# A change to a kernel

A Trainium2 kernel in raw Bass. Each change is traced through the code before it is run; then its result is given, and at the end why.

## The inputs

From the reference program:

~~~python
kernel_name = 'mk_flamingo_gated_d2_seqx_r4_f7f0a2'
~~~

The reference program's inputs, by name, type and shape:

~~~text
x: float32 [8, 256, 256]
ctx_1024: float32 [8, 120, 256]
mask_Bx1x1xS2_ff0: float32 [8, 1, 1, 120]
g_xattn: float32 [2]
g_ffn: float32 [2]
L0_xattn_Wq: float32 [256, 256]
L0_xattn_bq: float32 [256]
L0_xattn_Wk: float32 [256, 256]
L0_xattn_bk: float32 [256]
L0_xattn_Wv: float32 [256, 256]
L0_xattn_bv: float32 [256]
L0_xattn_Wo: float32 [256, 256]
L0_xattn_bo: float32 [256]
L0_ffn_router_w: float32 [256, 8]
L0_ffn_w_gate: float32 [8, 256, 688]
L0_ffn_w_up: float32 [8, 256, 688]
L0_ffn_w_down: float32 [8, 688, 256]
L1_xattn_Wq: float32 [256, 256]
L1_xattn_bq: float32 [256]
L1_xattn_Wk: float32 [256, 256]
L1_xattn_bk: float32 [256]
L1_xattn_Wv: float32 [256, 256]
L1_xattn_bv: float32 [256]
L1_xattn_Wo: float32 [256, 256]
L1_xattn_bo: float32 [256]
L1_ffn_router_w: float32 [8, 256]
L1_ffn_w1_all: float32 [8, 256, 256]
L1_ffn_w2_all: float32 [8, 256, 256]
~~~

## The kernel

This version passes the check below. Parts that the changes do not touch are left out, as marked.

~~~python
from contextlib import ExitStack
import concourse.bass as bass
from concourse import mybir
F32 = mybir.dt.float32
BF16 = mybir.dt.bfloat16
I32 = mybir.dt.int32
U32 = mybir.dt.uint32
ALU = mybir.AluOpType
ACT = mybir.ActivationFunctionType
X = mybir.AxisListType.X
P = 128
NEG = -1000000000.0
def need(eng, sem, value):
    if not isinstance(value, int) or value > 0:
        eng.wait_ge(sem, value)
def apart(eng, passed, *waits):
    for sem, v in waits:
        need(eng, sem, v)
    if any(not isinstance(v, int) for _, v in waits):
        eng.sem_inc(passed, 1)
def flamingo_kernel(nc, x, ctx_rows, mask, g_xattn, g_ffn, attn_w, attn_b, router_w, experts, out):
    NB, S, D = x.shape
    K = ctx_rows.shape[1]
    H = 16
    DH = D // H
    HP = P // DH
    KT = D // P
    NT = NB * S // P
    QT = S // P
    NE = router_w[0].shape[1]
    TOPK = 2
    CH = 4 * K
    HID = [experts[0][0].shape[2], experts[1][0].shape[2]]
    KD = [-(-h // P) for h in HID]
    MAX_BLOCKS = (NT * P * TOPK + NE * (P - 1)) // P
    REGION = NT * P + P
    UPW = [2 * HID[0], HID[1]]
    EW = [KT * UPW[l] + KD[l] * D for l in range(2)]
    U3 = 3
    assert MAX_BLOCKS % U3 == 0 and QT == 2 and KT == 2
    xs_dram = nc.dram_tensor("xs_dram", [NE * REGION, D], F32, kind="Internal").ap()
    ys_dram = nc.dram_tensor("ys_dram", [MAX_BLOCKS * P, D], F32, kind="Internal").ap()
    es = ExitStack()
    with es:
        def sb(name, shape, dt=F32):
            return es.enter_context(nc.sbuf_tensor(name, shape, dt))
        def sem(name):
            return es.enter_context(nc.semaphore(name))
# ... lines 49 to 55 left out
        bv = sb("bv", [P, 2, D])
        bo = sb("bo", [P, 2, D])
        gates = sb("gates", [P, 4])
        tg = sb("tg", [P, 4])
        mask3 = sb("mask3", [P, NB, K], BF16)
        ctx_sb = sb("ctx_sb", [P, D])
        ctxT = sb("ctxT", [P, KT, K])
        kT = sb("kT", [P, KT, K])
        v_tmp = sb("v_tmp", [P, D])
        v_pad = sb("v_pad", [P, H, 4 * DH])
        xn1 = sb("xn1", [P, QT, D])
        xn1T = sb("xn1T", [P, KT, S])
        qT = sb("qT", [P, KT, S])
        pT = sb("pT", [P, 2, 4 * P])
        rsums = sb("rsums", [P, KT, 2, P])
        cT = sb("cT", [P, KT, P])
        xn2 = sb("xn2", [P, QT, D])
        share = sb("share", [P, 3968])
        s_sb = share[:, 0:2 * HP * K].rearrange("p (h n) -> p h n", h=2)
        kbd = share[:, 2 * HP * K:4 * HP * K].rearrange("p (m h k) -> p m h k", m=2, h=HP)
        xg = share[:, 0:768].rearrange("p (u d) -> p u d", u=U3)
        xgT = share[:, 768:1024].rearrange("p (k n) -> p k n", k=KT)
        act_sb = share[:, 1024:1712]
        h_sb = share[:, 1712:2400]
# ... lines 80 to 82 left out
        p_buf = w_all[:, (NE - 1) * EW[0]:(NE - 1) * EW[0] + 2 * H * K].rearrange("p (q n) -> p q n", q=2)
# ... lines 84 to 126 left out
        ident = sb("ident", [P, P])
# ... lines 128 to 137 left out
        ps = es.enter_context(nc.psum_tensor("ps", [P, 8, 512], F32))
# ... lines 139 to 147 left out
        D_ga = sem("results_gathered")
        D_out = [sem(f"out_stored{i}") for i in range(2)]
        C_g = sem("consts_pool")
        C_v = sem("consts_vector")
        C_a = sem("gates_ready")
        p_k, p_xnT, p_q, p_v, p_ctx = (sem(n) for n in ("k_psum", "xn1T_psum", "q_psum", "v_psum", "ctxT_psum"))
        p_s, p_t, p_pv, p_o = (sem(n) for n in ("scores_psum", "probsT_psum", "ctx_chunk_psum", "o_psum"))
        p_x2, p_lg, p_rk = (sem(n) for n in ("xn2T_psum", "logits_psum", "rank_psum"))
        a_k, a_xnT, a_q, a_ctx = (sem(n) for n in ("k_sb_ready", "xn1T_ready", "q_ready", "ctxT_ready"))
        a_t, a_exp, a_x2, a_lg = (sem(n) for n in ("probsT_ready", "exp_ready", "xn2T_ready", "logits_ready"))
        d_v, d_max, d_sub, d_c = (sem(n) for n in ("v_ready", "max_ready", "shifted_ready", "cT_ready"))
        d_o, d_res, d_st2, d_mv2, d_xn2 = (sem(n) for n in ("o_read", "residual_ready", "stats2_ready", "meanvar2_ready", "xn2_ready"))
        d_st1, d_mv1, d_xn1 = (sem(n) for n in ("stats1_ready", "meanvar1_ready", "xn1_ready"))
        d_r1, d_mask, d_rk, d_slot, d_cum = (sem(n) for n in ("route_step", "mask_ready", "rank_read", "slots_ready", "cum_ready"))
        d_r2 = sem("route2_step")
        d_keep = sem("batch_kept")
        d_f = sem("final_route_step")
        d_rs = sem("inverse_sums_ready")
        d_m = sem("mask_split_step")
        d_tm = sem("top_max_ready")
        d_comb, d_c1, d_yn = (sem(n) for n in ("combined", "combine_step", "gather_index_ready"))
        g_kbd, g_ve2, g_rs2, g_ve1, g_rs1, g_vp = (sem(n) for n in (
            "kbd_ready", "vareps2", "rstd2_ready", "vareps1", "rstd1_ready", "vpad_ready"))
        f_cnt = sem("count_psum")
        f_exp = sem("top_exp_ready")
        b_x, b_up, b_h, b_hT, b_y = (sem(n) for n in ("blkT_psum", "up_psum", "h_used", "hT_psum", "y_psum"))
        e_x, e_act, e_hT, e_hTv, e_y, e_h = (sem(n) for n in ("blkT_ready", "act_ready", "hT_ready_a", "hT_ready_v", "y_ready", "h_ready"))
# ... lines 175 to 177 left out
        NSMALL = 2 * 5 + 3
        def run_steps(eng, l, step):
            step(-1, False, True, True, False)
            step(0, True, True, True, False)
            step(1, True, True, True, True)
            with eng.Fori(2, NB - 2) as b:
                step(b, True, True, True, True)
            step(NB - 2, True, True, False, True)
            step(NB - 1, True, False, False, True)
            step(NB, False, False, False, True)
        def run_blocks(eng, l, step):
            for j in range(U3 + 1):
                step(j, j % U3, (j - 1) // U3, j == 0, False)
            with eng.Fori(1, (MAX_BLOCKS - U3) // U3) as i:
                for u in range(U3):
                    step(U3 * i + (1 + u), (1 + u) % U3, i, False, False)
            for j in (MAX_BLOCKS - 2, MAX_BLOCKS - 1):
                step(j, j % U3, (j - 1) // U3, False, j == MAX_BLOCKS - 1)
        UP = [[(0, 0, 344), (1, HID[0], 344), (2, 344, 344), (3, HID[0] + 344, 344)], [(0, 0, HID[1])]]
        DOWN = [[(c, min(P, HID[l] - c * P)) for c in range(KD[l])] for l in range(2)]
        @block.sync
        def _(sp):
            xv = x.rearrange("b (t p) d -> p (b t) d", p=P)
            def load_ctx(l, b):
                sp.dma_start(ctx_sb[0:K, :], ctx_rows[b % NB if isinstance(b, int) else b, :, :]).then_inc(L_ctx, 16)
            def load_att(l):
                for i in (1, 0, 2, 3):
                    sp.dma_start(w_att[:, i, :, :], attn_w[l][i].rearrange("(k p) n -> p k n", p=P)).then_inc(L_w, 16)
            sp.dma_start(x_sb[:, 0:2, :], xv[:, 0:2, :]).then_inc(L_x[0], 16)
            sp.dma_start(ctx_sb[0:K, :], ctx_rows[0, :, :]).then_inc(L_ctx, 16)
            load_att(0)
            for l in range(2):
                q_b, k_b, v_b, o_b = attn_b[l]
                sp.dma_start(bq[:, l, :], q_b).then_inc(L_small, 16)
                sp.dma_start(bk[:, l, :], k_b).then_inc(L_small, 16)
                sp.dma_start(bv[:, l, :], v_b.unsqueeze(0).to_broadcast([P, D])).then_inc(L_small, 16)
                sp.dma_start(bo[:, l, :], o_b.unsqueeze(0).to_broadcast([P, D])).then_inc(L_small, 16)
                sp.dma_start(wr[:, l, :, :], router_w[l].rearrange("(k p) n -> p k n", p=P)).then_inc(L_small, 16)
            sp.dma_start(mask_bc, mask.unsqueeze(0).to_broadcast([P, NB, K])).then_inc(L_small, 16)
            sp.dma_start(gates[:, 0:2], g_xattn.unsqueeze(0).to_broadcast([P, 2])).then_inc(L_small, 16)
            sp.dma_start(gates[:, 2:4], g_ffn.unsqueeze(0).to_broadcast([P, 2])).then_inc(L_small, 16)
            for i, (a, z) in enumerate(((2, 4), (4, 8), (8, 16))):
                sp.dma_start(x_sb[:, a:z, :], xv[:, a:z, :]).then_inc(L_x[i + 1], 16)
            for l in range(2):
                with sp.Fori(1, NB) as b:
                    sp.wait_ge(p_ctx, NB * l + b)
                    sp.dma_start(ctx_sb[0:K, :], ctx_rows[bass.ds(b, 1), :, :].rearrange("b k d -> (b k) d")).then_inc(L_ctx, 16)
                sp.wait_ge(p_ctx, NB * (l + 1))
                if l == 0:
                    sp.dma_start(ctx_sb[0:K, :], ctx_rows[0, :, :]).then_inc(L_ctx, 16)
                    sp.wait_ge(p_o, NT)
                    load_att(1)
                sp.wait_ge(D_sc, 16 * TOPK * NT * (l + 1))
                sp.wait_ge(D_pad, 16 * NE * (l + 1))
                sp.wait_ge(d_f, 16 + 22 * l)
                def load_block(j, u):
                    J = MAX_BLOCKS * l + j
                    if not (isinstance(j, int) and j < U3):
                        sp.wait_ge(b_x, J - U3 + 1)
                    row = sp.value_load(xrow_i[0:1, bass.ds(j, 1)], min_val=0, max_val=NE * REGION - P)
                    sp.dma_start(xg[:, u, :], xs_dram[bass.ds(row, P), :]).then_inc(L_xg[u], 16)
                def store_block(j, u):
                    J = MAX_BLOCKS * l + j
                    sp.wait_ge(e_y, J + 1)
                    sp.dma_start(ys_dram[bass.ds(j * P, P), :], y_sb[:, u, :]).then_inc(D_y[u], 16)
                for j in range(U3):
                    load_block(j, j)
                with sp.Fori(1, MAX_BLOCKS // U3) as i:
                    for u in range(U3):
                        load_block(U3 * i + u, u)
                        store_block(U3 * i + (u - U3), u)
                for j in range(MAX_BLOCKS - U3, MAX_BLOCKS):
                    store_block(j, j % U3)
            ov = out.rearrange("b (t p) d -> p b t d", p=P)
            for b in range(NB):
                sp.wait_ge(d_comb, NT + 2 * (b + 1))
                sp.dma_start(ov[:, b, :, :], x_sb[:, 2 * b:2 * b + 2, :]).then_inc(D_out[b % 2], 16)
            sp.wait_ge(D_out[0], 16 * NB // 2)
            sp.wait_ge(D_out[1], 16 * NB // 2)
        @block.gpsimd
        def _(g):
            g.memset(ident[:], 0.0).then_inc(C_g, 1)
            g.memset(hmask[:], 1.0).then_inc(C_g, 1)
            g.memset(tri[:], 1.0).then_inc(C_g, 1)
            g.memset(ones[:], 1.0).then_inc(C_g, 1)
            g.memset(lower[:], 1.0).then_inc(C_g, 1)
            g.memset(mhalf[:], -0.5).then_inc(C_g, 1)
            g.wait_ge(C_g, 6)
            g.affine_select(out=ident[:], in_=ident[:], compare_op=ALU.not_equal, fill=1.0, base=0,
                            pattern=[[-1, P]], channel_multiplier=1).then_inc(C_g, 1)
            g.affine_select(out=hmask[:], in_=hmask[:], compare_op=ALU.is_ge, fill=0.0, base=0,
                            pattern=[[-DH, HP]], channel_multiplier=1).then_inc(C_g, 1)
            g.wait_ge(C_g, 8)
            g.affine_select(out=hmask[:], in_=hmask[:], compare_op=ALU.is_ge, fill=0.0, base=DH - 1,
                            pattern=[[DH, HP]], channel_multiplier=-1).then_inc(C_g, 1)
            g.affine_select(out=tri[:], in_=tri[:], compare_op=ALU.is_ge, fill=0.0, base=-1,
                            pattern=[[1, P]], channel_multiplier=-1).then_inc(C_g, 1)
            g.affine_select(out=lower[:], in_=lower[:], compare_op=ALU.is_ge, fill=0.0, base=-1,
                            pattern=[[1, NE], [-1, NE]], channel_multiplier=0).then_inc(C_g, 1)
            def ramp(t, n, step, base, per):
                return g.iota(t, pattern=[[step, n]], base=base, channel_multiplier=per,
                              allow_small_or_imprecise_dtypes=True)
            ramp(iota8[:], NE, 1, 0, 0)
            ramp(eR[:], NE, REGION, 0, 0)
            ramp(padbase[:], NE, REGION, 0, 1)
            ramp(thr[:], NT, P, 0, 0).then_inc(C_g, 1)
            ramp(jrow[:], MAX_BLOCKS, 1, 0, 0).then_inc(C_g, 1)
            g.memset(v_pad[:], 0.0).then_inc(C_g, 1)
            g.wait_ge(C_g, 14)
            for s in range(2):
                g.memset(v_pad[:, s::2, (2 + s) * DH:(3 + s) * DH], 1.0).then_inc(C_g, 1)
            def rstd(mv, ve, out_, ready, s_ve, v_ve, s_out):
                g.tensor_scalar(ve, mv, 1e-5, None, ALU.add).then_inc(s_ve, 1)
                g.wait_ge(s_ve, v_ve)
                g.tensor_tensor(out_, ve, ready, ALU.pow).then_inc(s_out, 1)
            for l in range(2):
                def ln1_rstd(B):
                    apart(g, g_passed, (d_mv1, 2 * B + 2))
                    rstd(mv1[:, :, 1], ve1[:], rstd1[:], mhalf[:], g_ve1, B + 1, g_rs1)
                def gather(B):
                    apart(g, g_passed, (d_yn, B + 1))
                    for t in range(2):
                        for k in range(TOPK):
                            g.indirect_dma_start(yg[:, 0, t, k, :], None, ys_dram,
                                                 bass.IndirectOffsetOnAxis(ap=ynow[:, t, k:k + 1], axis=0)
                                                 ).then_inc(D_ga, 16)
                def ln2_rstd(U, qt):
                    apart(g, g_passed, (d_mv2, U + 1))
                    rstd(mv2[:, qt, 1:2], ve2[:, qt:qt + 1], rstd2[:, qt:qt + 1], mhalf[:, 0:1], g_ve2, U + 1, g_rs2)
# ... lines 307 to 311 left out
                def step(b, cur, nxt, nn, prev):
                    B = NB * l + b
                    if nxt:
                        g.wait_ge(a_k, B + 2)
                        if cur:
                            g.wait_ge(p_s, 4 * B + 4)
                        g.tensor_tensor(kbd, kT[:, :, :].unsqueeze(2).to_broadcast([P, KT, HP, K]),
                                        hmask[:, :].unsqueeze(1).unsqueeze(3).to_broadcast([P, KT, HP, K]),
                                        ALU.mult).then_inc(g_kbd, 1)
                    if cur:
                        ln2_rstd(2 * B, 0)
                    if nn and l == 1:
                        gather(b + 2)
                    if prev:
                        apart(g, g_passed, (d_slot, B))
                        for t in range(2):
                            for k in range(TOPK):
                                g.indirect_dma_start(xs_dram, bass.IndirectOffsetOnAxis(ap=slot_now[:, t, k:k + 1], axis=0),
                                                     xn1[:, t, :], None).then_inc(D_sc, 16)
                    if cur:
                        ln2_rstd(2 * B + 1, 1)
                    if nxt:
                        apart(g, g_passed, (d_v, B + 2), (p_pv, 8 * B + 8 if cur else 0))
                        for s in range(2):
                            i = g.tensor_copy(v_pad[0:K, s::2, s * DH:(s + 1) * DH],
                                              v_tmp[0:K, :].rearrange("p (g s d) -> p s g d", s=2, d=DH)[:, s, :, :])
                        i.then_inc(g_vp, 1)
                    if nn:
                        ln1_rstd(B + 2)
# ... lines 341 to 357 left out
        def _(a):
# ... lines 359 to 379 left out
            for l in range(2):
                def ctx_evac(B):
                    a.wait_ge(p_ctx, B + 1)
                    if not (isinstance(B, int) and B == 0):
                        a.wait_ge(p_v, B)
                    a.copy(ctxT[:, :, :], ps[:, 7, 0:KT * K].rearrange("p (k n) -> p k n", k=KT)).then_inc(a_ctx, 1)
                def t_evac(U, c):
                    a.wait_ge(p_t, 4 * U + c + 1)
                    need(a, p_pv, 4 * U + c - 1)
                    a.copy(pT[0:K, c % 2, :], ps[0:K, 4 + c % 2, :]).then_inc(a_t, 1)
                def exp(U, qt, h):
                    a.wait_ge(d_sub, 2 * U + h + 1)
                    need(a, p_t, 4 * U - 4)
                    a.activation(p_buf[:, qt, h * HP * K:(h + 1) * HP * K], s_sb[:, h, :], ACT.Exp).then_inc(a_exp, 1)
                def x2_evac(U):
                    a.wait_ge(p_x2, U + 1)
                    need(a, p_lg, U)
                    a.copy(xn2T[:, :, :], ps[:, 7, 0:KT * P].rearrange("p (k n) -> p k n", k=KT)).then_inc(a_x2, 1)
                def lg_evac(U, B, qt):
                    a.wait_ge(p_lg, U + 1)
                    need(a, d_mask, B)
                    a.copy(logits[:, qt, :], ps[:, 7, 0:NE]).then_inc(a_lg, 1)
                ctx_evac(NB * l)
                def step(b, cur, nxt, nn, prev):
                    B = NB * l + b
                    U = 2 * B
                    if cur:
                        t_evac(U, 0)
                        t_evac(U, 1)
                    if nxt:
                        a.wait_ge(p_k, B + 2)
                        need(a, g_kbd, B + 1)
                        for m in range(KT):
                            i = a.activation(kT[:, m, :], ps[:, 7, m * K:(m + 1) * K], ACT.Identity, bias=bk[:, l, m:m + 1])
                        i.then_inc(a_k, 1)
                    if cur:
                        t_evac(U, 2)
                    if nxt:
                        a.wait_ge(p_xnT, B + 2)
                        need(a, p_q, B + 1)
                        a.copy(xn1T[:, :, :], ps[:, 7, :].rearrange("p (k n) -> p k n", k=KT)).then_inc(a_xnT, 1)
                    if cur:
                        t_evac(U, 3)
                    if nxt:
                        a.wait_ge(p_q, B + 2)
                        need(a, p_s, 4 * B + 4)
                        for m in range(KT):
                            i = a.activation(qT[:, m, :], ps[:, 7, m * S:(m + 1) * S], ACT.Identity,
                                             bias=bq4[:, l, m:m + 1], scale=0.25)
                        i.then_inc(a_q, 1)
                    if cur:
                        exp(U + 1, 1, 1)
                    if prev:
                        x2_evac(U - 1)
                        lg_evac(U - 1, B - 1, 1)
                    if nxt:
                        exp(U + 2, 0, 0)
                    if cur:
                        t_evac(U + 1, 0)
                        t_evac(U + 1, 1)
                    if nxt:
                        exp(U + 2, 0, 1)
                    if cur:
                        t_evac(U + 1, 2)
                        x2_evac(U)
                        t_evac(U + 1, 3)
                        lg_evac(U, B, 0)
                    if nxt:
                        exp(U + 3, 1, 0)
                    if nn:
                        ctx_evac(B + 2)
                run_steps(a, l, step)
                if l == 0:
                    a.wait_ge(p_t, 4 * NT)
                    a.wait_ge(p_lg, NT)
                    load_experts(0, [NE - 1])
                a.wait_ge(d_f, 17 + 22 * l)
                a.activation(top8[:, :, :], top8[:, :, :], ACT.Exp).then_inc(f_exp, 1)
                def blk(j, u, i, first, last):
                    J = MAX_BLOCKS * l + j
# ... lines 460 to 471 left out
                    n = min(4, KD[l])
                    a.copy(hT[:, 0:n, :], ps[:, 4, 0:n * P].rearrange("p (c n) -> p c n", c=n)).then_inc(e_hT, 1)
                run_blocks(a, l, blk)
                if l == 0:
# ... lines 476 to 478 left out
        def _(v):
            v.memset(cumb[:], 0.0).then_inc(C_v, 1)
            v.wait_ge(L_small, 16 * NSMALL)
            v.tensor_scalar(mask_bc, mask_bc, NEG, None, ALU.mult).then_inc(C_v, 1)
            v.memset(mask3[:], 0.0).then_inc(C_v, 1)
            v.wait_ge(C_a, 2)
            for l in range(2):
                v.tensor_scalar(bo[:, l, :], bo[:, l, :], tg[:, l:l + 1], None, ALU.mult).then_inc(C_v, 1)
            v.wait_ge(C_v, 5)
            for part in range(3):
# ... lines 489 to 492 left out
                v.wait_ge(d_m, 3 * part + 3)
            v.wait_ge(C_g, 14)
            for l in range(2):
                F = 22 * l
                def ln1_stats(B, b, loaded=None):
                    if loaded is not None:
                        v.wait_ge(loaded, 16)
                    for t in range(2):
                        v.bn_stats(st1[:, t, :], x_sb[:, 2 * b + t, :] if isinstance(b, int) else
                                   x_sb[:, bass.ds(2 * b + t, 1), :]).then_inc(d_st1, 1)
                    for t in range(2):
                        apart(v, d_passed, (d_st1, 2 * B + t + 1))
                        v.bn_aggr(mv1[:, t, :], st1[:, t, :]).then_inc(d_mv1, 1)
                def ln1_apply(B, b):
                    v.wait_ge(g_rs1, B + 1)
                    v.wait_ge(d_mv1, 2 * B + 2)
                    need(v, p_xnT, B)
                    need(v, D_sc, 64 * (B - 2))
                    for t in range(2):
                        i = v.tensor_scalar(xn1[:, t:t + 1, :], x_sb[:, bass.ds(2 * b + t, 1), :], mv1[:, t, 0:1],
                                            rstd1[:, t:t + 1], ALU.subtract, ALU.mult)
                    i.then_inc(d_xn1, 1)
                def combine(B, b):
                    v.wait_ge(D_ga, 64 * (B + 1))
                    for k in range(TOPK):
                        for t in range(2):
                            if k:
                                v.wait_ge(d_c1, 2 * B + t + 1)
                            xt = x_sb[:, bass.ds(2 * b + t, 1), :]
                            v.scalar_tensor_tensor(
                                out=xt, in0=yg[:, 0, t, k:k + 1, :], scalar=wcomb[:, bass.ds(2 * b + t, 1), k:k + 1].rearrange("p a b -> p (a b)"),
                                in1=xt, op0=ALU.mult, op1=ALU.add).then_inc(d_comb if k else d_c1, 1)
                def next_index(B, b):
                    apart(v, d_passed, (D_ga, 64 * B))
                    v.tensor_copy(ynow[:, :, :], yslot[:, bass.ds(2 * b, 2), :]).then_inc(d_yn, 1)
                def shift(U, h):
                    v.wait_ge(p_s, 2 * U + h + 1)
                    sps = ps[:, 2 * h:2 * h + 2, 0:CH].rearrange("p c (h k) -> p c h k", h=4)
                    s4 = s_sb[:, h, :].rearrange("p (c h k) -> p c h k", c=2, h=4)
                    m4 = mx[:, h, :].rearrange("p (c h) -> p c h", c=2)
                    need(v, a_exp, 2 * U + h - 1)
                    v.tensor_reduce(m4, sps, X, ALU.max).then_inc(d_max, 1)
                    v.wait_ge(d_max, 2 * U + h + 1)
                    v.tensor_tensor(s4, sps, m4.unsqueeze(3).to_broadcast([P, 2, 4, K]),
                                    ALU.subtract).then_inc(d_sub, 1)
                def divide(U):
                    v.wait_ge(p_pv, 4 * U + 4)
                    need(v, d_c, U)
                    both = ps[:, 6, :].rearrange("p (k g q) -> p k g q", k=KT, g=2)
                    for r0 in (0, 64):
                        v.reciprocal(rsums[r0:r0 + 32, :, :, :], both[r0 + 32:r0 + 64, :, :, :]).then_inc(d_rs, 1)
                    need(v, p_o, U)
                    v.wait_ge(d_rs, 2 * U + 2)
                    for g4 in range(4):
                        r0 = 64 * (g4 % 2)
                        i = v.tensor_tensor(cT[32 * g4:32 * g4 + 32, :, :], both[r0:r0 + 32, :, g4 // 2, :],
                                            rsums[r0:r0 + 32, :, g4 // 2, :], ALU.mult)
                    i.then_inc(d_c, 1)
                def residual(U, T, qt):
                    v.wait_ge(p_o, U + 1)
                    xt = x_sb[:, bass.ds(T, 1), :]
                    v.scalar_tensor_tensor(out=xt, in0=ps[:, 7, 0:D].unsqueeze(1), scalar=tg[:, l:l + 1], in1=xt,
                                           op0=ALU.mult, op1=ALU.add).then_inc(d_o, 1)
                    v.wait_ge(d_o, U + 1)
                    v.tensor_tensor(xt, xt, bo[:, l, :].unsqueeze(1), ALU.add).then_inc(d_res, 1)
                    apart(v, d_passed, (d_res, U + 1))
                    v.bn_stats(st2[:, qt, :], xt).then_inc(d_st2, 1)
                    apart(v, d_passed, (d_st2, U + 1))
                    v.bn_aggr(mv2[:, qt, :], st2[:, qt, :]).then_inc(d_mv2, 1)
                def keep(B, nxt):
                    if nxt:
                        v.wait_ge(p_xnT, B + 3)
                    need(v, D_sc, 64 * B)
                    v.wait_ge(d_xn2, 2 * B + 2)
                    v.tensor_copy(xn1[:, :, :], xn2[:, :, :]).then_inc(d_keep, 1)
                def ln2_apply(U, T, B, qt):
                    v.wait_ge(g_rs2, U + 1)
                    v.wait_ge(d_mv2, U + 1)
                    if qt == 0:
                        need(v, d_keep, B)
                    v.tensor_scalar(xn2[:, qt:qt + 1, :], x_sb[:, bass.ds(T, 1), :], mv2[:, qt, 0:1], rstd2[:, qt:qt + 1],
                                    ALU.subtract, ALU.mult).then_inc(d_xn2, 1)
                def route1(B, b):
                    apart(v, d_passed, (a_lg, 2 * B + 2))
# ... lines 577 to 586 left out
                    v.tensor_tensor(oh, iota8[:, :].unsqueeze(1).unsqueeze(1).to_broadcast([P, 2, TOPK, NE]),
                                    idxf[:, :, :].unsqueeze(3).to_broadcast([P, 2, TOPK, NE]), ALU.is_equal).then_inc(d_r1, 1)
                    v.wait_ge(d_r1, 7 * B + 7)
                    need(v, p_rk, B)
                    need(v, d_cum, 2 * B)
                    v.tensor_tensor(maskb[:, :, :], oh[:, :, 0, :], oh[:, :, 1, :], ALU.add).then_inc(d_mask, 1)
                def route2(B, b):
                    v.wait_ge(p_rk, B + 1)
                    v.tensor_tensor(rk[:, :, :], ps[:, 7, 0:2 * NE].rearrange("p (t e) -> p t e", t=2),
                                    eR[:, :].unsqueeze(1).to_broadcast([P, 2, NE]), ALU.add).then_inc(d_rk, 1)
                    v.wait_ge(d_rk, B + 1)
                    v.tensor_tensor(prod[:, :, :, :], onehot[:, bass.ds(2 * b, 2), :, :],
                                    rk[:, :, :].unsqueeze(2).to_broadcast([P, 2, TOPK, NE]), ALU.mult).then_inc(d_r2, 1)
                    v.tensor_tensor(cumb[:, :], cumb[:, :], maskb[:, 0, :], ALU.add).then_inc(d_cum, 1)
                    v.wait_ge(d_r2, 2 * B + 1)
                    v.tensor_reduce(slotf[:, bass.ds(2 * b, 2), :], prod[:, :, :, :], X, ALU.add).then_inc(d_r2, 1)
                    v.wait_ge(d_cum, 2 * B + 1)
                    v.tensor_tensor(cumb[:, :], cumb[:, :], maskb[:, 1, :], ALU.add).then_inc(d_cum, 1)
                    apart(v, d_passed, (d_r2, 2 * B + 2), (D_sc, 64 * B))
                    v.tensor_copy(slot_now[:, :, :], slotf[:, bass.ds(2 * b, 2), :]).then_inc(d_slot, 1)
                def value_bias(B):
                    v.wait_ge(p_v, B + 1)
                    need(v, g_vp, B)
                    v.tensor_tensor(v_tmp[0:K, :], ps[0:K, 7, 0:D], bv[0:K, l, :], ALU.add).then_inc(d_v, 1)
                if l == 1:
                    next_index(0, 0)
                    combine(0, 0)
                    v.wait_ge(d_comb, 2)
                ln1_stats(NB * l, 0, L_x[0] if l == 0 else None)
                ln1_apply(NB * l, 0)
                def step(b, cur, nxt, nn, prev):
                    B = NB * l + b
                    U = 2 * B
                    if nxt:
                        value_bias(B + 1)
                    if cur:
                        divide(U)
                    if nxt:
                        shift(U + 2, 0)
                    if prev:
                        route1(B - 1, b - 1)
                    if cur:
                        residual(U, 2 * b, 0)
                    if nxt:
                        shift(U + 2, 1)
                    if prev:
                        keep(B - 1, nxt)
                    if cur:
                        ln2_apply(U, 2 * b, B, 0)
                    if prev:
                        route2(B - 1, b - 1)
                    if nn and l == 1:
                        next_index(b + 2, b + 2)
                    if cur:
                        divide(U + 1)
                    if nxt:
                        shift(U + 3, 0)
                    if cur:
                        residual(U + 1, 2 * b + 1, 1)
                    if nxt:
                        shift(U + 3, 1)
                    if cur:
                        ln2_apply(U + 1, 2 * b + 1, B, 1)
                    if nn:
                        if l == 1:
                            combine(b + 2, b + 2)
                            apart(v, d_passed, (d_comb, 2 * (b + 2) + 2))
                        if l == 0 and not cur:
                            v.wait_ge(L_x[1], 16)
                        if l == 0 and cur and not prev:
                            v.wait_ge(L_x[2], 16)
                            v.wait_ge(L_x[3], 16)
                        ln1_stats(B + 2, b + 2)
                        ln1_apply(B + 2, b + 2)
# ... lines 661 to 666 left out
                v.wait_ge(d_f, F + 1)
                v.tensor_tensor(pad_i[:, :], cnt[:, :], padbase[:, :], ALU.add).then_inc(d_f, 1)
                c16 = cmpb[:, 0:NE * NT].rearrange("p (e t) -> p e t", e=NE)
                v.tensor_tensor(c16, cnt[:, :].unsqueeze(2).to_broadcast([P, NE, NT]),
                                thr[:, :].unsqueeze(1).to_broadcast([P, NE, NT]), ALU.is_gt).then_inc(d_f, 1)
                v.wait_ge(d_f, F + 3)
                v.tensor_reduce(nb[:, :], c16, X, ALU.add).then_inc(d_f, 1)
                v.wait_ge(d_f, F + 4)
                c8 = cmpb[:, 0:NE * NE].rearrange("p (e f) -> p e f", e=NE)
                v.tensor_tensor(c8, lower[:, :, :], bc(nb[:, :], NE), ALU.mult).then_inc(d_f, 1)
                v.wait_ge(d_f, F + 5)
                v.tensor_reduce(sbk[:, :], c8, X, ALU.add).then_inc(d_f, 1)
                v.wait_ge(d_f, F + 6)
                v.tensor_scalar(tot1[:, :], nb[:, NE - 1:NE], sbk[:, NE - 1:NE], -1.0, ALU.add, ALU.add).then_inc(d_f, 1)
                v.wait_ge(d_f, F + 7)
                v.tensor_scalar(jc[:, :], jrow[:, :], tot1[:, 0:1], None, ALU.min).then_inc(d_f, 1)
# ... lines 683 to 686 left out
                v.wait_ge(d_f, F + 9)
                v.tensor_reduce(be[:, :], cj, X, ALU.add).then_inc(d_f, 1)
                v.wait_ge(d_f, F + 10)
                v.tensor_tensor(cj, cj, bc(sbk[:, :], MAX_BLOCKS), ALU.mult).then_inc(d_f, 1)
                v.wait_ge(d_f, F + 11)
                v.tensor_reduce(sbx[:, :], cj, X, ALU.max).then_inc(d_f, 1)
                v.wait_ge(d_f, F + 12)
                v.tensor_tensor(jc[:, :], jc[:, :], sbx[:, :], ALU.subtract).then_inc(d_f, 1)
                v.wait_ge(d_f, F + 13)
                v.tensor_scalar(jc[:, :], jc[:, :], float(P), -float(REGION), ALU.mult, ALU.add).then_inc(d_f, 1)
                v.wait_ge(d_f, F + 14)
                v.scalar_tensor_tensor(out=xrow_i[:, :], in0=be[:, :], scalar=float(REGION), in1=jc[:, :],
                                       op0=ALU.mult, op1=ALU.add).then_inc(d_f, 1)
                v.tensor_scalar(woff_i[:, :], be[:, :], float(EW[l]), -float(EW[l]), ALU.mult, ALU.add).then_inc(d_f, 1)
                v.wait_ge(d_tm, l + 1)
                v.tensor_tensor(top8[:, :, :], top8[:, :, :], zsum[:, :].unsqueeze(2).to_broadcast([P, NT, 8]),
                                ALU.subtract).then_inc(d_f, 1)
                v.scalar_tensor_tensor(out=yoff[:, :], in0=sbk[:, :], scalar=float(P), in1=eR[:, :],
                                       op0=ALU.mult, op1=ALU.subtract).then_inc(d_f, 1)
                v.wait_ge(d_f, F + 18)
                c32 = cmpb[:, 0:NT * TOPK * NE].rearrange("p (n e) -> p n e", e=NE)
                v.tensor_tensor(c32, onehot[:, :, :, :].rearrange("p t k e -> p (t k) e"), bc(yoff[:, :], NT * TOPK),
                                ALU.mult).then_inc(d_f, 1)
                v.wait_ge(d_f, F + 19)
                v.tensor_reduce(yslot[:, :, :].rearrange("p t k -> p (t k)"), c32, X, ALU.add).then_inc(d_f, 1)
                v.wait_ge(d_f, F + 20)
                v.tensor_tensor(yslot[:, :, :], yslot[:, :, :], slotf[:, :, :], ALU.add).then_inc(d_f, 1)
                v.memset(cumb[:], 0.0).then_inc(d_f, 1)
                def blk(j, u, i, first, last):
                    J = MAX_BLOCKS * l + j
                    if first:
                        x_evac(J, j)
                    if l == 0:
                        for q in range(2):
# ... lines 721 to 723 left out
                            v.tensor_tensor(h_sb[:, 344 * q:344 * q + 344], act_sb[:, 344 * q:344 * q + 344],
                                            ps[:, 2 * q + 1, 0:344], ALU.mult).then_inc(e_h, 1)
                    else:
                        v.wait_ge(e_act, 2 * MAX_BLOCKS + j + 1)
                        v.wait_ge(b_hT, 2 * MAX_BLOCKS + j)
                        v.tensor_tensor(h_sb[:, 0:HID[1]], act_sb[:, 0:HID[1]], act_sb[:, 0:HID[1]], ALU.mult).then_inc(e_h, 1)
                    if not last:
                        x_evac(J + 1, j + 1)
# ... lines 732 to 741 left out
                def x_evac(J, j):
                    v.wait_ge(b_x, J + 1)
                    need(v, b_up, 4 * j if l == 0 else 4 * MAX_BLOCKS + j)
                    v.tensor_copy(xgT[:, :, :], ps[:, 7, 0:KT * P].rearrange("p (k n) -> p k n", k=KT)).then_inc(e_x, 1)
                def y_evac(J, u, i):
                    v.wait_ge(b_y, J + 1)
                    need(v, D_y[u], 16 * i + 16 * (MAX_BLOCKS // U3) * l)
                    v.tensor_copy(y_sb[:, u, :], ps[:, 6, 0:D]).then_inc(e_y, 1)
                v.wait_ge(f_exp, l + 1)
                e01 = top8[:, :, 0:TOPK]
                v.tensor_reduce(zsum[:, :], top8[:, :, :], X, ALU.add).then_inc(C_v, 1)
                v.tensor_tensor(wcomb[:, :, 0], top8[:, :, 0], top8[:, :, 1], ALU.add).then_inc(C_v, 1)
                v.wait_ge(C_v, 5 + 6 * l + 2)
                v.scalar_tensor_tensor(out=zsum[:, :], in0=zsum[:, :], scalar=1e-6 if l == 0 else 0.0, in1=wcomb[:, :, 0],
                                       op0=ALU.mult, op1=ALU.add).then_inc(C_v, 1)
                v.wait_ge(C_v, 5 + 6 * l + 3)
                v.reciprocal(zsum[:, :], zsum[:, :]).then_inc(C_v, 1)
                v.wait_ge(C_v, 5 + 6 * l + 4)
                v.tensor_scalar(zsum[:, :], zsum[:, :], tg[:, 2 + l:3 + l], None, ALU.mult).then_inc(C_v, 1)
                v.wait_ge(C_v, 5 + 6 * l + 5)
                v.tensor_tensor(wcomb[:, :, :], e01, zsum[:, :].unsqueeze(2).to_broadcast([P, NT, TOPK]), ALU.mult).then_inc(C_v, 1)
                v.wait_ge(C_v, 5 + 6 * l + 6)
                run_blocks(v, l, blk)
            with v.Fori(0, NB) as b:
                apart(v, d_passed, (D_ga, 64 * b + 64 * NB))
                v.tensor_copy(ynow[:, :, :], yslot[:, bass.ds(2 * b, 2), :]).then_inc(d_yn, 1)
                combine(b + NB, b)
        @block.tensor
        def _(t):
            t.wait_ge(C_g, 16)
            for l in range(2):
                def ctx_t(B):
                    t.wait_ge(L_ctx, 16 * (B + 1))
                    for k in range(KT):
                        i = t.transpose(ps[:, 7, k * K:(k + 1) * K], ctx_sb[0:K, k * P:(k + 1) * P], ident[0:K, 0:K])
                    i.then_inc(p_ctx, 1)
                def k_proj(B):
                    t.wait_ge(a_ctx, B + 1)
                    for m in range(KT):
                        for k in range(KT):
                            i = t.matmul(ps[:, 7, m * K:(m + 1) * K], w_att[:, 1, k, m * P:(m + 1) * P], ctxT[:, k, :],
                                         start=(k == 0), stop=(k == KT - 1))
                    i.then_inc(p_k, 1)
                def x_t(B):
                    t.wait_ge(d_xn1, B + 1)
                    t.wait_ge(a_k, B + 1)
                    for k in range(KT):
                        for q in range(QT):
                            i = t.transpose(ps[:, 7, k * S + q * P:k * S + (q + 1) * P], xn1[:, q, k * P:(k + 1) * P], ident[:, :])
                    i.then_inc(p_xnT, 1)
                def q_proj(B):
                    t.wait_ge(a_xnT, B + 1)
                    for m in range(KT):
                        for k in range(KT):
                            i = t.matmul(ps[:, 7, m * S:(m + 1) * S], w_att[:, 0, k, m * P:(m + 1) * P], xn1T[:, k, :],
                                         start=(k == 0), stop=(k == KT - 1))
                    i.then_inc(p_q, 1)
                def v_proj(B):
                    t.wait_ge(a_q, B + 1)
                    for k in range(KT):
                        i = t.matmul(ps[0:K, 7, 0:D], ctxT[:, k, :], w_att[:, 2, k, :], start=(k == 0), stop=(k == KT - 1))
                    i.then_inc(p_v, 1)
                def score(b, U, qt, c):
                    h = c // 2
                    if c % 2 == 0:
                        need(t, d_sub, 2 * U + h - 1)
                    if l == 0:
                        t.matmul(ps[:, c, 0:CH].rearrange("p (h k) -> p h k", h=4), ones[0:96, :],
                                 mask3[0:96, bass.ds(b, 1), :].to_broadcast([96, 4, K]), start=True, stop=False)
                    i = t.matmul(ps[:, c, 0:CH], qT[:, h, qt * P:(qt + 1) * P],
                                 kbd[:, h, 4 * (c % 2):4 * (c % 2) + 4, :], start=(l == 1), stop=True)
                    if c % 2 == 1:
                        i.then_inc(p_s, 1)
                def probs_t(U, qt, c):
                    if c % 2 == 0:
                        t.wait_ge(a_exp, 2 * U + c // 2 + 1)
                    need(t, a_t, 4 * U + c - 1)
                    for h in range(4):
                        i = t.transpose(ps[0:K, 4 + c % 2, h * P:(h + 1) * P],
                                        p_buf[:, qt, (4 * c + h) * K:(4 * c + h + 1) * K], ident[:, :])
                    i.then_inc(p_t, 1)
                def values(U, B, c):
                    t.wait_ge(a_t, 4 * U + c + 1)
                    if c == 0:
                        t.wait_ge(g_vp, B + 1)
                        need(t, d_c, U)
                    for h4 in range(4):
                        h = 4 * c + h4
                        g4 = (h % HP) // 2
                        col = 2 * (h // HP) + g4 // 2
                        i = t.matmul(ps[64 * (g4 % 2):64 * (g4 % 2) + 64, 6, col * P:(col + 1) * P], v_pad[0:K, h, :],
                                     pT[0:K, c % 2, h4 * P:(h4 + 1) * P], start=(h % 2 == 0), stop=(h % 2 == 1))
                    i.then_inc(p_pv, 1)
                def out_proj(U):
                    t.wait_ge(d_c, U + 1)
                    for k in range(KT):
                        i = t.matmul(ps[:, 7, 0:D], cT[:, k, :], w_att[:, 3, k, :], start=(k == 0), stop=(k == KT - 1))
                    i.then_inc(p_o, 1)
                def x2_t(U, qt):
                    t.wait_ge(d_xn2, U + 1)
                    for k in range(KT):
                        i = t.transpose(ps[:, 7, k * P:(k + 1) * P], xn2[:, qt, k * P:(k + 1) * P], ident[:, :])
                    i.then_inc(p_x2, 1)
                def route(U):
                    t.wait_ge(a_x2, U + 1)
                    for k in range(KT):
                        i = t.matmul(ps[:, 7, 0:NE], xn2T[:, k, :], wr[:, l, k, :], start=(k == 0), stop=(k == KT - 1))
                    i.then_inc(p_lg, 1)
                def ranks(B):
                    t.wait_ge(d_mask, B + 1)
                    need(t, d_cum, 2 * B)
                    t.matmul(ps[:, 7, 0:NE], tri[:, :], maskb[:, 0, :], start=True, stop=False)
                    t.matmul(ps[:, 7, 0:NE], ones[:, :], cumb[:, :], start=False, stop=True)
                    t.matmul(ps[:, 7, NE:2 * NE], tri[:, :], maskb[:, 1, :], start=True, stop=False)
                    t.matmul(ps[:, 7, NE:2 * NE], ones[:, :], maskb[:, 0, :], start=False, stop=False)
                    t.matmul(ps[:, 7, NE:2 * NE], ones[:, :], cumb[:, :], start=False, stop=True).then_inc(p_rk, 1)
# ... lines 858 to 863 left out
                def step(b, cur, nxt, nn, prev):
                    B = NB * l + b
                    U = 2 * B
# ... lines 867 to 874 left out
                    if nxt:
                        x_t(B + 1)
                    if cur:
                        values(U, B, 1)
                        probs_t(U, 0, 3)
                    if nxt:
                        q_proj(B + 1)
                    if cur:
                        values(U, B, 2)
                    if nxt:
                        v_proj(B + 1)
                    if cur:
                        values(U, B, 3)
                    if nxt:
                        t.wait_ge(g_kbd, B + 2)
                        t.wait_ge(a_q, B + 2)
                        score(b + 1, U + 2, 0, 0)
                    if prev:
                        if nxt:
                            t.wait_ge(d_v, B + 2)
                        x2_t(U - 1, 1)
                    if nxt:
                        score(b + 1, U + 2, 0, 1)
# ... lines 898 to 901 left out
                    if cur:
                        if prev:
                            t.wait_ge(a_lg, U)
                        else:
                            t.wait_ge(d_v, B + 2)
# ... lines 907 to 912 left out
                    if prev:
                        if cur:
                            t.wait_ge(d_o, U + 1)
                        else:
                            t.wait_ge(a_lg, U)
                        ranks(B - 1)
                    if cur:
                        values(U + 1, B, 0)
                        probs_t(U + 1, 1, 2)
                        if prev:
                            t.wait_ge(d_rk, B)
                        x2_t(U, 0)
                        values(U + 1, B, 1)
                        probs_t(U + 1, 1, 3)
                        values(U + 1, B, 2)
                        route(U)
                        values(U + 1, B, 3)
                    if nxt:
                        score(b + 1, U + 3, 1, 0)
                        score(b + 1, U + 3, 1, 1)
                        score(b + 1, U + 3, 1, 2)
                    if cur:
                        t.wait_ge(a_lg, U + 1)
                        out_proj(U + 1)
                    if nxt:
                        score(b + 1, U + 3, 1, 3)
                    if nn:
# ... lines 940 to 950 left out
                def block_t(j, u, i):
                    J = MAX_BLOCKS * l + j
                    t.wait_ge(L_xg[u], 16 * i + (16 + 16 * (MAX_BLOCKS // U3) * l))
                    need(t, e_x, J)
                    for k in range(KT):
                        i = t.transpose(ps[:, 7, k * P:(k + 1) * P], xg[:, u, k * P:(k + 1) * P], ident[:, :])
                    i.then_inc(b_x, 1)
                def up(j):
                    J = MAX_BLOCKS * l + j
# ... lines 960 to 983 left out
                def down(j):
                    J = MAX_BLOCKS * l + j
# ... lines 986 to 1005 left out
def kernel(**inputs):
# ... lines 1007 to 1011 left out
    def dram(name, a):
        a = np.ascontiguousarray(a)
        arrays[name] = a
        return nc.dram_tensor(name, a.shape, mybir.dt.from_np(a.dtype), kind="ExternalInput").ap()
    I = {k: np.asarray(v) for k, v in inputs.items()}
# ... lines 1017 to 1028 left out
    out = nc.dram_tensor("out", x.shape, F32, kind="ExternalOutput").ap()
# ... lines 1030 to 1034 left out
~~~

## The check

Each version is built for the chip and then run in the instruction-level simulator with its race detector on. The run must end, and the outputs must be finite and agree with the reference within bounds. A version can fail by a data race, a semaphore race, a deadlock, NaN or inf, wrong values, a read of memory that it has not written, or a refusal by the build. The simulator fills memory that was never written with NaN and refuses most reads of bytes that still belong to an earlier tile. The race detector takes semaphore waits and drains, with what follows from them, as order. Queue order serves between TensorE's matmuls and transposes, except in the row-tile case below; on another engine it does not order a compute instruction's write after an earlier compute instruction's read, whatever the distance. It also counts as data races, when nothing orders them, two engines on one PSUM bank and 32-partition quadrant, reads included; two matmuls from different row tiles of one tiling mode into one bank and quadrant; and two Pool instructions in which different Q7 cores both read or both write the same 16 partitions, the cores being counted from each operand's start partition. A wait on an engine's compute instruction covers its earlier compute instructions. Most reads of SBUF or PSUM bytes last written under another tensor's name are refused, padding included.

## Change 1, to the kernel above

~~~diff
--- before.py
+++ after.py
@@ -62,12 +62,15 @@
         ctxT = sb("ctxT", [P, KT, K])
         kT = sb("kT", [P, KT, K])
         v_tmp = sb("v_tmp", [P, D])
-        v_pad = sb("v_pad", [P, H, 4 * DH])
+        v_pad = sb("v_pad", [P, H, 2 * DH])
         xn1 = sb("xn1", [P, QT, D])
         xn1T = sb("xn1T", [P, KT, S])
         qT = sb("qT", [P, KT, S])
         pT = sb("pT", [P, 2, 4 * P])
-        rsums = sb("rsums", [P, KT, 2, P])
+        rT = sb("rT", [P, KT, P])
+        rsum = sb("rsum", [P, QT, H])
+        rinv = sb("rinv", [P, QT, H])
+        rinv16 = sb("rinv16", [P, H, DH])
         cT = sb("cT", [P, KT, P])
         xn2 = sb("xn2", [P, QT, D])
         share = sb("share", [P, 3968])
@@ -154,7 +157,7 @@
         p_s, p_t, p_pv, p_o = (sem(n) for n in ("scores_psum", "probsT_psum", "ctx_chunk_psum", "o_psum"))
         p_x2, p_lg, p_rk = (sem(n) for n in ("xn2T_psum", "logits_psum", "rank_psum"))
         a_k, a_xnT, a_q, a_ctx = (sem(n) for n in ("k_sb_ready", "xn1T_ready", "q_ready", "ctxT_ready"))
-        a_t, a_exp, a_x2, a_lg = (sem(n) for n in ("probsT_ready", "exp_ready", "xn2T_ready", "logits_ready"))
+        a_t, a_exp, a_rt, a_x2, a_lg = (sem(n) for n in ("probsT_ready", "exp_ready", "rinvT_ready", "xn2T_ready", "logits_ready"))
         d_v, d_max, d_sub, d_c = (sem(n) for n in ("v_ready", "max_ready", "shifted_ready", "cT_ready"))
         d_o, d_res, d_st2, d_mv2, d_xn2 = (sem(n) for n in ("o_read", "residual_ready", "stats2_ready", "meanvar2_ready", "xn2_ready"))
         d_st1, d_mv1, d_xn1 = (sem(n) for n in ("stats1_ready", "meanvar1_ready", "xn1_ready"))
@@ -162,7 +165,7 @@
         d_r2 = sem("route2_step")
         d_keep = sem("batch_kept")
         d_f = sem("final_route_step")
-        d_rs = sem("inverse_sums_ready")
+        d_sum, d_ri, a_re, p_rt = (sem(n) for n in ("sums_ready", "rinv_ready", "rinv_spread", "rinvT_psum"))
         d_m = sem("mask_split_step")
         d_tm = sem("top_max_ready")
         d_comb, d_c1, d_yn = (sem(n) for n in ("combined", "combine_step", "gather_index_ready"))
@@ -283,9 +286,6 @@
             ramp(thr[:], NT, P, 0, 0).then_inc(C_g, 1)
             ramp(jrow[:], MAX_BLOCKS, 1, 0, 0).then_inc(C_g, 1)
             g.memset(v_pad[:], 0.0).then_inc(C_g, 1)
-            g.wait_ge(C_g, 14)
-            for s in range(2):
-                g.memset(v_pad[:, s::2, (2 + s) * DH:(3 + s) * DH], 1.0).then_inc(C_g, 1)
             def rstd(mv, ve, out_, ready, s_ve, v_ve, s_out):
                 g.tensor_scalar(ve, mv, 1e-5, None, ALU.add).then_inc(s_ve, 1)
                 g.wait_ge(s_ve, v_ve)
@@ -399,6 +399,14 @@
                     a.wait_ge(p_lg, U + 1)
                     need(a, d_mask, B)
                     a.copy(logits[:, qt, :], ps[:, 7, 0:NE]).then_inc(a_lg, 1)
+                def spread(U, qt):
+                    a.wait_ge(d_ri, 2 * U + 2)
+                    need(a, p_rt, U)
+                    a.copy(rinv16[:, :, :], rinv[:, qt, :].unsqueeze(2).to_broadcast([P, H, DH])).then_inc(a_re, 1)
+                def rt_evac(U):
+                    a.wait_ge(p_rt, U + 1)
+                    need(a, d_c, U)
+                    a.copy(rT[:, :, :], ps[:, 6, KT * P:2 * KT * P].rearrange("p (k q) -> p k q", k=KT)).then_inc(a_rt, 1)
                 ctx_evac(NB * l)
                 def step(b, cur, nxt, nn, prev):
                     B = NB * l + b
@@ -406,6 +414,7 @@
                     if cur:
                         t_evac(U, 0)
                         t_evac(U, 1)
+                        spread(U, 0)
                     if nxt:
                         a.wait_ge(p_k, B + 2)
                         need(a, g_kbd, B + 1)
@@ -429,6 +438,7 @@
                         i.then_inc(a_q, 1)
                     if cur:
                         exp(U + 1, 1, 1)
+                        rt_evac(U)
                     if prev:
                         x2_evac(U - 1)
                         lg_evac(U - 1, B - 1, 1)
@@ -444,6 +454,8 @@
                         x2_evac(U)
                         t_evac(U + 1, 3)
                         lg_evac(U, B, 0)
+                        spread(U + 1, 1)
+                        rt_evac(U + 1)
                     if nxt:
                         exp(U + 3, 1, 0)
                     if nn:
@@ -535,19 +547,20 @@
                     v.wait_ge(d_max, 2 * U + h + 1)
                     v.tensor_tensor(s4, sps, m4.unsqueeze(3).to_broadcast([P, 2, 4, K]),
                                     ALU.subtract).then_inc(d_sub, 1)
+                def totals(U, qt, h):
+                    v.wait_ge(a_exp, 2 * U + h + 1)
+                    hs = slice(h * HP, (h + 1) * HP)
+                    v.tensor_reduce(rsum[:, qt, hs], p_buf[:, qt, h * HP * K:(h + 1) * HP * K]
+                                    .rearrange("p (h k) -> p h k", h=HP), X, ALU.add).then_inc(d_sum, 1)
+                    v.wait_ge(d_sum, 2 * U + h + 1)
+                    need(v, a_re, U - 1)
+                    v.reciprocal(rinv[:, qt, hs], rsum[:, qt, hs]).then_inc(d_ri, 1)
                 def divide(U):
                     v.wait_ge(p_pv, 4 * U + 4)
-                    need(v, d_c, U)
-                    both = ps[:, 6, :].rearrange("p (k g q) -> p k g q", k=KT, g=2)
-                    for r0 in (0, 64):
-                        v.reciprocal(rsums[r0:r0 + 32, :, :, :], both[r0 + 32:r0 + 64, :, :, :]).then_inc(d_rs, 1)
+                    v.wait_ge(a_rt, U + 1)
                     need(v, p_o, U)
-                    v.wait_ge(d_rs, 2 * U + 2)
-                    for g4 in range(4):
-                        r0 = 64 * (g4 % 2)
-                        i = v.tensor_tensor(cT[32 * g4:32 * g4 + 32, :, :], both[r0:r0 + 32, :, g4 // 2, :],
-                                            rsums[r0:r0 + 32, :, g4 // 2, :], ALU.mult)
-                    i.then_inc(d_c, 1)
+                    v.tensor_tensor(cT[:, :, :], ps[:, 6, 0:KT * P].rearrange("p (k q) -> p k q", k=KT), rT[:, :, :],
+                                    ALU.mult).then_inc(d_c, 1)
                 def residual(U, T, qt):
                     v.wait_ge(p_o, U + 1)
                     xt = x_sb[:, bass.ds(T, 1), :]
@@ -620,6 +633,7 @@
                     if nxt:
                         value_bias(B + 1)
                     if cur:
+                        totals(U + 1, 1, 1)
                         divide(U)
                     if nxt:
                         shift(U + 2, 0)
@@ -637,6 +651,9 @@
                         route2(B - 1, b - 1)
                     if nn and l == 1:
                         next_index(b + 2, b + 2)
+                    if nxt:
+                        totals(U + 2, 0, 0)
+                        totals(U + 2, 0, 1)
                     if cur:
                         divide(U + 1)
                     if nxt:
@@ -647,6 +664,8 @@
                         shift(U + 3, 1)
                     if cur:
                         ln2_apply(U + 1, 2 * b + 1, B, 1)
+                    if nxt:
+                        totals(U + 3, 1, 0)
                     if nn:
                         if l == 1:
                             combine(b + 2, b + 2)
@@ -768,7 +787,7 @@
                 combine(b + NB, b)
         @block.tensor
         def _(t):
-            t.wait_ge(C_g, 16)
+            t.wait_ge(C_g, 14)
             for l in range(2):
                 def ctx_t(B):
                     t.wait_ge(L_ctx, 16 * (B + 1))
@@ -828,10 +847,16 @@
                     for h4 in range(4):
                         h = 4 * c + h4
                         g4 = (h % HP) // 2
-                        col = 2 * (h // HP) + g4 // 2
-                        i = t.matmul(ps[64 * (g4 % 2):64 * (g4 % 2) + 64, 6, col * P:(col + 1) * P], v_pad[0:K, h, :],
+                        i = t.matmul(ps[32 * g4:32 * g4 + 32, 6, (h // HP) * P:(h // HP + 1) * P], v_pad[0:K, h, :],
                                      pT[0:K, c % 2, h4 * P:(h4 + 1) * P], start=(h % 2 == 0), stop=(h % 2 == 1))
                     i.then_inc(p_pv, 1)
+                def rinv_t(U):
+                    t.wait_ge(a_re, U + 1)
+                    need(t, a_rt, U)
+                    for k in range(KT):
+                        i = t.transpose(ps[:, 6, (KT + k) * P:(KT + k + 1) * P],
+                                        rinv16[:, k * HP:(k + 1) * HP, :].rearrange("p h d -> p (h d)"), ident[:, :])
+                    i.then_inc(p_rt, 1)
                 def out_proj(U):
                     t.wait_ge(d_c, U + 1)
                     for k in range(KT):
@@ -885,6 +910,7 @@
                         v_proj(B + 1)
                     if cur:
                         values(U, B, 3)
+                        rinv_t(U)
                     if nxt:
                         t.wait_ge(g_kbd, B + 2)
                         t.wait_ge(a_q, B + 2)
@@ -927,6 +953,7 @@
                         values(U + 1, B, 2)
                         route(U)
                         values(U + 1, B, 3)
+                        rinv_t(U + 1)
                     if nxt:
                         score(b + 1, U + 3, 1, 0)
                         score(b + 1, U + 3, 1, 1)
~~~

### Trace

1. The diff, hunk by hunk.
 - v_pad shrinks to [P,16,32]. rsums goes; rT, rsum, rinv and rinv16 arrive.
 - Semaphores a_rt, d_sum, d_ri, a_re, p_rt arrive; d_rs goes.
 - Pool loses its C_g wait and the two ones-memsets.
 - ACT gains spread and rt_evac (PSUM bank 6, columns 256 to 511).
 - DVE gains totals on p_buf, and divide is rewritten.
 - TensorE waits C_g 14. values writes 32-row outputs in columns 0 to 255 of bank 6, and rinv_t writes columns 256 to 511.
 - Calls are placed in the three step functions.

2. Space and layout. Removed per partition: 2048 B of rsums and 2048 B of v_pad. Added: 1024 + 128 + 128 + 1024 = 2304 B, so use falls. Head h lands at partition 32*g4 + 16*(h%2) + d, which is 16*(h%8)+d. The rinv_t input `rinv16[:, k * HP:(k + 1) * HP, :]` transposes row (h d) to the same 16*(h%8)+d. Columns of half k are k*128 on both sides. The result has cT's former layout. rT covers all 128 partitions.

3. Start flags in bank 6. The Trainium skill's PSUM page says a starting matmul clears the bits of the whole bank on its quadrant. Does that break a pair? h=0 starts and h=1 accumulates immediately after, both in quadrant 0; h=2 and 3 use quadrant 1. No group is open when another starts in the quadrant. h=8 clears bits for h=0's columns, but keeps the data. rinv_t comes after values(U,3), so it too leaves finished data alone. The outputs of 32 partitions start at 0, 32, 64 and 96, which are legal column tiles.

4. C_g. Increments: 6 memsets, 2 selects (8), 3 selects (11), thr 12, jrow 13, v_pad 14. The total is 14, so `t.wait_ge(C_g, 14)` is met. The deleted Pool wait also ordered hmask and v_pad for Pool itself. Is that lost? kbd waits a_k B+2; ACT's kT copy waits p_k, whose TensorE matmul follows the wait on 14. The v_pad copy waits d_v, issued by DVE after `v.wait_ge(C_g, 14)`. mhalf lies under the wait on 6. All three stay ordered. The first v_pad copy fills 16 columns; the other 16 hold the memset zeros.

5. Counts of totals. Step -1 (l=0, U=-2): totals(0,0,0), (0,0,1), (1,1,0), waiting a_exp 1, 2, 3. ACT issues exp(0,0,0), exp(0,0,1), exp(1,1,0) in that step and exp(1,1,1) in step 0, where totals(1,1,1) waits 4. d_sum and d_ri run 1, 2, 3, 4 identically. Middle b=5, U=10: totals(11,1,1) waits 24, totals(12) waits 25 and 26, totals(13,1,0) waits 27. Last of layer 0, b=7, U=14: totals(15,1,1) waits 32. In layer 1 B starts at 8, so unit 16 continues with 33.

6. Overwrites in the new small tiles.
 - rinv: totals(U) has `need(v, a_re, U - 1)`, covering spread(U-2), the last reader of that qt slot.
 - rsum: a DVE write follows an earlier DVE read, which queue order does not order. totals(12,0,0) waits for exp(12,0,0); ACT ran spread(10,0) before it, and that waited d_ri 22, which covers both reciprocals of unit 10. totals(13,1,0) follows exp(13,1,0), behind spread(11,1), which waited 24. The next step's h=1 half is later still.
 - rinv16: spread waits p_rt U, so transpose U-1 has read it.
 - rT: rt_evac waits d_c U, so divide(U-1) has read it.
 - cT: `need(v, p_o, U)` covers out_proj(U-1) and with it the earlier cT write.

7. p_buf now has a DVE reader, while exp waits only d_sub and p_t. Can exp overwrite before totals reads? exp(12,0,0) waits for shift(12,0); DVE issues that in step 5, while totals(10,0,*) sit in step 4. exp(13,1,0) waits for shift(13,0), after totals(11,1,0) of step 4. exp(13,1,1) waits for shift(13,1), after totals(11,1,1) at the head of step 5. A wait on a later DVE instruction covers the earlier totals, so each overwrite is ordered.

8. At the end of layer 0, `load_experts(0, [NE - 1])` overwrites p_buf's place after p_t and p_lg waits only. Is the last totals done? In step 7 ACT's spread(15,1) waits d_ri 32, which is after totals(15,1,1). The load is issued later from ACT, so it is covered. load_experts itself is left out.

9. Bank 6 between engines. rinv_t(U) comes after values(U,3) on TensorE. rt_evac(U) waits p_rt U+1. divide(U) waits a_rt U+1 before reading bank 6, so ACT and DVE reads do not overlap. values(U+1,0) waits d_c U+1, hence both readers are done. After rinv_t(U) TensorE goes to scores, not bank 6, until that wait. For the block phase down is left out, but out_proj(15) in layer 0 and out_proj(31) in layer 1 already waited d_c 16 and 32, putting the last attention read before it on TensorE.

10. Deadlock, b=5, U=10.
 - ACT's spread(10,0) needs d_ri 22 (DVE step 4) and p_rt 10 (TensorE step 4).
 - rinv_t(10) needs a_re 11, behind t_evac(10,3) work that ACT does without it.
 - DVE's totals(11,1,1) needs exp(11,1,1), which needs shift(11,1) of step 4. value_bias before it needs v_proj, which TensorE issues before rinv_t.
 - rt_evac(10) follows and divide(10) proceeds.
 - totals(12,0,1) needs exp(12,0,1), behind t_evac(11,1), which needs p_pv 44, the values of unit 10, done.
 - spread(11,1) needs d_ri 24 and p_rt 11, both earlier.
 - rinv_t(11) precedes score(13), and divide(11) precedes shift(13,0) and exp(13,1,0), and then totals(13,1,0) at the tail.

 No cycle appears in the printed lines; some TensorE step lines are left out.

11. Step ends. In step -1, cur is false: no spread, divide or rinv_t, on any engine. In step 7, nxt is false: in layer 0 totals(15,1,1), divide(14), divide(15) and both spreads run, all matched. In step 8 none run. Counts end equal: d_c, a_rt, p_rt, a_re 16 per layer.

12. Operands. ACT reads a broadcast of SBUF and reads fp32 PSUM. DVE's product has one PSUM input, the other being SBUF. Transposes are fp32 into PSUM. Pool touches no PSUM. Each softmax row has a maximum of exp(0)=1, so the reciprocal is finite.

13. Weighing. No fault follows. The riskiest new access is totals reading p_buf beside exp's overwrite. It is closed by exp's wait on d_sub, which stands behind totals in DVE order, and at layer end by spread's `a.wait_ge(d_ri, 2 * U + 2)`. The forecast is a pass, with residual doubt in the unprinted lines.

Verdict before the run: it passes the check (chance of passing: 88 in 100).

### Result

The version passed the check.

## Why change 1 passed

A near version failed with a data race:

~~~text
PsumBankConflict: PSUM bank conflict (core 0): PE WRITE(ps) and the earlier Activation READ(ps) both use PSUM bank 6, partitions 64-95, and nothing orders them: the earlier instruction is Activation instruction #52 and engine PE is only synchronized with Activation instructions through #50.
Prior Instruction I-1077 : ACT TensorCopy wait:S[rinvT_psum]>=1 out=[dt.float32@rT_set:[[256, 128], [1, 256]]] in=[dt.float32@ps_set+3328:[[4096, 128], [1, 256]]]  update:S[rinvT_ready]++1
[cut]
~~~

From that version to this one:

~~~diff
--- before.py
+++ after.py
@@ -907,9 +907,9 @@
                     if cur:
                         values(U, B, 2)
+                    if nxt:
+                        v_proj(B + 1)
+                    if cur:
+                        values(U, B, 3)
                         rinv_t(U)
-                    if nxt:
-                        v_proj(B + 1)
-                    if cur:
-                        values(U, B, 3)
                     if nxt:
                         t.wait_ge(g_kbd, B + 2)
@@ -952,7 +952,7 @@
                         probs_t(U + 1, 1, 3)
                         values(U + 1, B, 2)
-                        rinv_t(U + 1)
                         route(U)
                         values(U + 1, B, 3)
+                        rinv_t(U + 1)
                     if nxt:
                         score(b + 1, U + 3, 1, 0)
~~~

Bank 6 holds the value sums in columns 0 to 255 and the transposed inverse sums in columns 256 to 511. It could break most easily where ACT's `rt_evac` reads the latter while TensorE still writes the bank. This version issues `rinv_t(U)` after `values(U, B, 3)`, so by queue order all value writes of the unit precede the transpose that `rt_evac` waits for. The next bank 6 write, chunk 0 of the next unit, stands behind `need(t, d_c, U)`. `divide` increments d_c after `v.wait_ge(a_rt, U + 1)`, so both readers are done.

The near version issued `rinv_t(U)` before `values(U, B, 3)`. The message's ACT read waits `rinvT_psum>=1` and starts at `ps_set+3328`, which is 6*512+256: `rt_evac(0)`. The PE write is on partitions 64-95. Chunk 3 is heads 12 to 15; head 12 gives g4 = 2 and rows 64 to 95, so the write is likely its first matmul. Chunk 3 waits only for a_t, which does not cover that read. The second hunk removes the same order for U + 1, not run separately.

The deciding rule, one bank and quadrant for two engines even at disjoint columns, comes from the message and the Trainium skill's PSUM page. On the chip it is a collision.

The trace in hindsight. The forecast was right. Step 9 decided it: transpose after chunk 3, then no bank 6 write until d_c. Step 13 ranked the p_buf overwrite as riskiest, while the near run broke in bank 6; step 7's closure of p_buf holds.

Step 10 is false in "behind t_evac(10,3) work": `spread(U, 0)` stands directly after `t_evac(U, 1)`, ahead of `t_evac(U, 2)`, so of unit 10's `t_evac` calls only (10,0) and (10,1) stand before a_re 11. Its finding of no cycle stands.

Steps 8, 9 and 10 touched left-out lines (load_experts, down, TensorE's step). The result settles their doubts for the simulator.

To carry over. When a change lets a second engine read part of a PSUM bank that TensorE is still filling, check that every TensorE write to that bank and quadrant comes before the instruction the reader waits for, or after a wait that covers the read, even at disjoint columns.
